# A change to a kernel

A Trainium2 kernel in raw Bass. Each change is traced through the code before it is run; then its result is given, and at the end why.

## The inputs

The reference program's inputs, by name, type and shape:

~~~text
x: float32 [4, 512, 256]
ctx_768: float32 [4, 512, 192]
L0_xattn_Wq: float32 [256, 1024]
L0_xattn_Wk: float32 [192, 1024]
L0_xattn_Wv: float32 [192, 1024]
L0_xattn_Wo: float32 [1024, 256]
L0_xattn_bo: float32 [256]
L0_xattn_q_down: float32 [256, 32]
L0_xattn_q_up: float32 [32, 1024]
L0_xattn_q_alpha: float32 [1]
L0_xattn_k_down: float32 [192, 32]
L0_xattn_k_up: float32 [32, 1024]
L0_xattn_k_alpha: float32 [1]
L0_xattn_v_down: float32 [192, 32]
L0_xattn_v_up: float32 [32, 1024]
L0_xattn_v_alpha: float32 [1]
L0_xattn_o_down: float32 [1024, 32]
L0_xattn_o_up: float32 [32, 256]
L0_xattn_o_alpha: float32 [1]
L0_xattn_Wk_ipa: float32 [192, 1024]
L0_xattn_Wv_ipa: float32 [192, 1024]
L0_ffn_wg1: float32 [256, 64]
L0_ffn_bg1: float32 [64]
L0_ffn_wg2: float32 [64, 8]
L0_ffn_w_in: float32 [8, 256, 512]
L0_ffn_w_out: float32 [8, 512, 256]
L1_xattn_Wq: float32 [256, 512]
L1_xattn_Wk: float32 [192, 512]
L1_xattn_Wv: float32 [192, 512]
L1_xattn_Wout: float32 [512, 256]
L1_xattn_bout: float32 [256]
L1_ffn_w_gate: float32 [1024, 256]
L1_ffn_w_up: float32 [1024, 256]
L1_ffn_w_down: float32 [256, 1024]
~~~

## The kernel

This version passes the check below. Parts that the changes do not touch are left out, as marked.

~~~python
from contextlib import ExitStack
import concourse.bass as bass
from concourse import mybir
F32 = mybir.dt.float32
FR = mybir.dt.float32r
BF16 = mybir.dt.bfloat16
F16 = mybir.dt.float16
I32 = mybir.dt.int32
U32 = mybir.dt.uint32
ALU = mybir.AluOpType
ACT = mybir.ActivationFunctionType
AX = mybir.AxisListType
P = 128
BANK = 512
B, N, D = 4, 512, 256
C = 192
CR = C // 2
QT = N // P
TILES = B * QT
KC = D // P
DH = 64
RANK = 32
EPS = 1e-5
# ... lines 24 to 29 left out
    def __init__(self, sem, per=1, by=None):
        self.sem, self.per, self.by = sem, per, by
# ... lines 32 to 37 left out
class Turn:
    def __init__(self, sem, base):
        self.sem, self.base = sem, base
def turn_of(stats, group, nc, name, total):
    made = stats["turns"].setdefault(group, {})
    if name not in made:
        made[name] = [stats["scope"].enter_context(nc.semaphore(f"{group}_{name}")), 0]
    turn = Turn(made[name][0], made[name][1])
    made[name][1] += total
    return turn
class Chain:
    def __init__(self, eng, sem, start=0):
        self.eng, self.sem, self.n = eng, sem, start
    def link(self, ins, by=0):
        self.n += 1
        ins.then_inc(self.sem, 1)
        self.eng.wait_ge(self.sem, self.n)
def bcast(ap, n):
    p, a = ap.shape
    return ap.rearrange("p (a o) -> p a o", o=1).broadcast_to([p, a, n])
def pool_copy(pool, out, in_, one):
    p, m, n = in_.shape
    return pool.tensor_tensor(out, in_, one[0:p, :].rearrange("p (a o) -> p a o", o=1).broadcast_to([p, m, n]), ALU.mult)
class ExpertWeights:
    E, H, PARTS, EARLY = 8, 512, 16, 10
    def __init__(self, nc, tag, stats, w):
        self.nc, self.tag, self.stats, self.w = nc, tag, stats, w
        self.room = ExitStack()
    def place(self):
        def sem(name):
            return self.stats["scope"].enter_context(self.nc.semaphore(f"{self.tag}_{name}"))
        E, H = self.E, self.H
        W = self.room.enter_context(self.nc.sbuf_tensor(f"{self.tag}_W", [P, E, 4, KC * H], F16))
        self.kinds = [W[:, :, n, :] if n % 2 == 0 else W[:, :, n, :].bitcast(BF16) for n in range(4)]
        self.WIN = [w.rearrange("p e (c n) -> p e c n", n=H) for w in self.kinds[0:2]]
        self.WOUT = [w.rearrange("p e (c n) -> p e c n", n=D) for w in self.kinds[2:4]]
        self.loaded = [sem(f"w_loaded{k}") for k in range(2)]
        self.rest_loaded = [sem(f"w_rest_loaded{k}") for k in range(2)]
        self.hi, self.split, self.split_v = sem("w_hi"), sem("w_split"), sem("w_split_v")
    def part(self, k):
        if k < self.EARLY:
            return k % 2, k // 2
        n = self.PARTS - self.EARLY
        return (k - self.EARLY) // (n // 2), self.EARLY // 2 + (k - self.EARLY) % (n // 2)
    def source(self, which, e):
        return self.w[("w_in", "w_out")[which]][e]
    def load(self, sp, k):
        which, e = self.part(k)
        if k >= 2:
            sp.wait_ge(self.split, 2 * (k - 1))
        src = self.source(which, e)
        sp.dma_start(self.raw[:, k % 2, :].rearrange("p (c n) -> p c n", n=src.shape[2]), src).then_inc(self.loaded[k % 2], 16)
    def half(self, j):
# ... lines 91 to 102 stand in the diff
        n = (self.PARTS - self.EARLY) // 2
        src = self.w[("w_in", "w_out")[which]][self.EARLY // 2:self.E]
        sp.dma_start(rest[:, which * n:(which + 1) * n, :].rearrange("p e (c n) -> p e c n", n=src.shape[3]),
                     src.rearrange("e p c n -> p e c n")).then_inc(self.rest_loaded[which], 16)
    def high(self, a, k, rest):
        which, e = self.part(k)
        a.wait_ge(self.rest_loaded[which], 16)
        a.activation(self.kinds[2 * which][:, e, :], rest[:, k - self.EARLY, :], ACT.Copy).then_inc(self.hi, 1)
    def low(self, v, k, rest):
        which, e = self.part(k)
        v.wait_ge(self.hi, 2 * self.EARLY + k - self.EARLY + 1)
        v.tensor_tensor(self.kinds[2 * which + 1][:, e, :], rest[:, k - self.EARLY, :], self.kinds[2 * which][:, e, :],
# ... lines 115 to 123 stand in the diff
    def place(self):
        def sb(name, shape, dt):
            return self.room.enter_context(self.nc.sbuf_tensor(f"{self.tag}_{name}", shape, dt, side="right"))
# ... lines 127 to 160 stand in the diff
    def round(self, a):
        a.wait_ge(self.scale, 1)
        for k in range(3):
            a.activation(self.raw[k][:, :], self.raw[k][:, :], ACT.Copy, bias=self.MAGIC,
                         scale=self.wr[:, k:k + 1]).then_inc(self.rounded, 1)
    def bound(self, v, k):
        v.wait_ge(self.rounded, k + 1)
        self.ch.link(v.tensor_scalar(self.raw[k][:, :], self.raw[k][:, :], self.MAGIC + 1.0, self.MAGIC - 1.0, ALU.min, ALU.max))
    def write(self, v, k):
        v.tensor_scalar(self.W[k][:, :], self.raw[k][:, :], self.MAGIC, None, ALU.subtract).then_inc(self.ready, 1)
def attention(nc, tag, X, ident, identh, stats, w, ctx_t, heads, ipa, scratch, x_in=None, routed=None, nxt=None, ffn=None):
    HD = heads * DH
    PAIRS = heads // 2
    OC = HD // P
    HALVES = HD // BANK
    U = PAIRS * QT
    G = B * U
    KEYS = N - IPA if ipa else N
    HIPA = heads * IPA
    RING, PRING, PTS, SLOTS, VBANKS = 3, 8, 4, 2, 4
# ... lines 181 to 189 stand in the diff
        at.setdefault(step, []).append((kind, b, k))
    for b in range(B):
        s0 = b * U
        for c in range(1, PAIRS):
            plan(s0 + 4 * c - 4, "q", b, c)
            plan(s0 + 4 * c - 2, "k", b, c)
        if ipa:
            for kt, u in enumerate((5, 7, 17, 19)):
                plan(s0 + u, "v", b, 2 * kt + 1)
            if b + 1 < B:
                for kt, u in enumerate((21, 23, 33, 35)):
                    plan(s0 + u, "v", b + 1, 2 * kt)
            plan(s0 + U + 3, "i", b, 0)
        if b + 1 < B:
            plan(s0 + U - 7, "x", b + 1, 0)
            plan(s0 + U - 5, "x", b + 1, 1)
            plan(s0 + U - 4, "q", b + 1, 0)
            plan(s0 + U - 2, "k", b + 1, 0)
        for half in range(HALVES):
            t0 = s0 + 16 * half + 22
            for qt in range(QT):
                plan(t0 + 2 * qt, "o", b, half * QT + qt)
                plan(t0 + 2 * qt + 3, "y", b, half * QT + qt)
    v_jobs = [("v", 0, 2 * kt) for kt in range(QT)] if ipa else [("v", b, kt) for b in range(B - 1) for kt in range(QT)]
    first = [("x", 0, 0), ("x", 0, 1), ("q", 0, 0), ("k", 0, 0)]
# ... lines 215 to 221 stand in the diff
    NV = len(v_jobs) + len(first)
    outs = [u for u in jobs if u[0] == "o"]
    OUT = {u: n for n, u in enumerate(outs)}
    ctx = ExitStack()
    first_out = ExitStack() if nxt else ctx
    with ctx:
        def sb(name, shape, dt, within=ctx):
            return within.enter_context(nc.sbuf_tensor(f"{tag}_{name}", shape, dt, side="right" if nxt and within is ctx else "left"))
        def sem(name, total):
            return turn_of(stats, "attn", nc, name, total)
        def ipa_sem(name):
            return sem(name, 0) if ipa else None
        def wait(eng, s, n):
            eng.wait_ge(s.sem, s.base + n)
        ps = ctx.enter_context(nc.psum_tensor(f"{tag}_ps", [P, 8, BANK], F32))
        S_BANK, O_BANK, PJ_BANK = 0, 4, 6
        PARTS = (("h", F16), ("l", BF16))
# ... lines 239 to 252 left out
        PT = [sb(f"PT{k}", [P, 2, 2 * QT, P], F16) for k in range(PTS)]
# ... lines 254 to 272 left out
        if nxt:
            first_out.close()
            nxt.place()
            nxt.raw = sb("wraw", [P, 2, nxt.E * P], F32)
        words = PHL[:, :, :, :].rearrange("p r s n -> p (r s n)").bitcast(F32)
        raw = [words[:, s * 2048:s * 2048 + 2 * HD] for s in range(2)]
# ... lines 279 to 297 left out
        w_loaded = [sem(f"w_{n}_loaded", 32 if ipa and n == "o" else 16) for n in WNAMES]
# ... lines 299 to 308 left out
        up_loaded = [ipa_sem(f"up_{n}_loaded") for n in WNAMES]
# ... lines 310 to 328 left out
        pt_loaded = [sem(f"pt_loaded{k}", 16 * TURNS * G // PTS) for k in range(PTS)]
# ... lines 330 to 333 left out
        pj_free = sem("pj_free", len(jobs))
        s_filled = sem("s_filled", G)
        max_ready = sem("max_ready", G)
        p_ready = sem("p_ready", 2 * G)
        pl_ready = sem("pl_ready", 2 * G)
        pv_done = sem("pv_done", G)
        o_rz = sem("o_rz", G // 2)
        o_ready = sem("o_ready", G // 2)
# ... lines 342 to 349 left out
        if ffn:
            ffn.signals()
        ln_links = ctx.enter_context(nc.semaphore(f"{tag}_ln_links"))
        def bank_of(u):
            n = JOB[u]
# ... lines 355 to 357 left out
        def _(sp):
            def weight(name):
                k = WNAMES.index(name)
                if k >= 2 and not (ipa and name == "o"):
                    wait(sp, w_split, k - 1)
                if ipa and name == "o":
                    wait(sp, up_split, 2)
                    for i in range(2):
                        sp.dma_start(late[i].rearrange("p (c n) -> p c n", n=D), w[name][:, 4 * i:4 * i + 4, :]).then_inc(w_loaded[k].sem, 16)
                    return
                sp.dma_start(raw[k % 2].rearrange("p (c n) -> p c n", n=w[name].shape[2]), w[name]).then_inc(w_loaded[k].sem, 16)
            def load_craw(b):
                if b == 1:
                    wait(sp, pj_filled, JOB["x", 0, 1] + 1)
# ... lines 372 to 383 left out
            def load_up(name):
                k = WNAMES.index(name)
                sp.dma_start(up_raw[name], w["up"][name]).then_inc(up_loaded[k].sem, 16)
            if ipa:
# ... lines 388 to 400 left out
                sp.dma_start(X[:, 0:QT, :], x_in[:, 0:QT, :]).then_inc(x_loaded.sem, 16)
                weight("k")
                weight("o")
                sp.dma_start(X[:, QT:TILES, :], x_in[:, QT:TILES, :]).then_inc(x_rest.sem, 16)
# ... lines 405 to 408 left out
                sp.dma_start(scratch["vwo"], VWOT.rearrange("p (c n) -> p c n", n=D)).then_inc(vwo_stored.sem, 16)
                wait(sp, vwo_stored, 16)
                load_vwo(0)
            else:
                weight("v")
# ... lines 414 to 419 stand in the diff
                weight("q")
                load_ct(2)
                load_ct(3)
                weight("o")
                sp.dma_start(bias[:, :], w["bias"]).then_inc(bias_loaded.sem, 16)
                wait(sp, mixed, 2)
                load_parts(1)
            for n in range(G):
                b, u = n // U, n % U
# ... lines 429 to 436 left out
                    sp.dma_start_transpose(out=PT[n % PTS][:, h:h + each, :, :].rearrange("p h k n -> p (h k) n"),
                                           in_=PHL[:, e:e + each, :, :].rearrange("p r s n -> p (r s n)")).then_inc(pt_loaded[n % PTS].sem, 16)
                if ipa and u == 29 and b + 2 < B:
                    wait(sp, pj_filled, JOB["x", b + 1, 1] + 1)
                    wait(sp, ct_stored[b], 16)
# ... lines 442 to 449 stand in the diff
                if ipa and u == 18 and b:
                    wait(sp, pj_filled, JOB["y", b - 1, 2 * QT - 1] + 1)
                    load_vwo(b)
                if n in LOAD_AT:
                    nxt.load(sp, LOAD_AT[n])
        @block.gpsimd
        def _(pool):
# ... lines 457 to 459 left out
            def lower(name):
                k = WNAMES.index(name)
                hi, lo = split_of[name]
                wait(pool, w_hi, k + 1)
                if ipa and name == "o":
                    for i in range(2):
                        c = slice(4 * i, 4 * i + 4)
                        last = pool.tensor_tensor(lo[:, c, :].rearrange("p c n -> p (c n)"), late[i],
                                                  hi[:, c, :].rearrange("p c n -> p (c n)"), ALU.subtract)
                    last.then_inc(w_split.sem, 1)
                    return
                pool.tensor_tensor(lo[:, :, :].rearrange("p c n -> p (c n)"), raw[k % 2],
                                   hi[:, :, :].rearrange("p c n -> p (c n)"), ALU.subtract).then_inc(w_split.sem, 1)
# ... lines 473 to 489 left out
            for n in range(G):
                b, u = n // U, n % U
# ... lines 492 to 498 left out
                if u == 8:
                    wait(pool, bias_loaded, 16)
                    wait(pool, xn_ready, b + 1)
                    xb = X[:, b * QT:(b + 1) * QT, :]
# ... lines 503 to 509 stand in the diff
            def lora(name):
                k = WNAMES.index(name)
                wait(pe, down_split, 1 if k == 0 else 2)
                wait(pe, up_split, k + 1)
# ... lines 514 to 516 left out
                for j in range(4):
# ... lines 518 to 522 left out
                    else:
                        kc, half = j // 2, j % 2
                        last = mm(ps[:, j, :], DS[:, d0 + kc * P:d0 + (kc + 1) * P], US[name][:, half * BANK:(half + 1) * BANK],
                                  start=True, stop=True)
                last.then_inc(lora_ready.sem, 1)
            def bank(u):
                n = JOB[u]
                ahead = VBANKS if n < NV else 2
                if n >= ahead:
                    wait(pe, pj_free, n - ahead + 1)
# ... lines 533 to 538 left out
            def project_v(b, k):
                kt, half = k // HALVES, k % HALVES
# ... lines 541 to 543 left out
                five(bank(("v", b, k)), lambda o, x, kc, s, a, z: mm(
                    o, t[:, x, kt * P:(kt + 1) * P], WV[s][:, kc, half * BANK:(half + 1) * BANK],
# ... lines 546 to 552 left out
            def project_q(b, c):
                if c == 0:
                    wait(pe, pj_free, JOB["x", b, 1] + 1)
# ... lines 556 to 576 left out
            def turn_out(b, k):
                half, qt = k // QT, k % QT
                wait(pe, o_ready, (b * U + 16 * (half + 1)) // 2)
                o = bank(("o", b, k))
                for c in range(4):
                    last = pe.transpose(o[:, c * P:(c + 1) * P], O[:, (b * HALVES + half) % 2, qt, c * P:(c + 1) * P], ident[:, :])
                last.then_inc(pj_filled.sem, 1)
            def project_y(b, k):
                half, qt = k // QT, k % QT
                wait(pe, pj_free, JOB["o", b, k] + 1)
                image = ipa and half == HALVES - 1
# ... lines 588 to 590 left out
                for c in range(4):
                    for n, (i, j) in enumerate(((0, 0), (0, 1), (1, 0))):
                        last = mm(o, OT[i][:, qt % 2, c, :], WO[j][:, 4 * half + c, :], start=(c == 0 and n == 0),
# ... lines 594 to 597 left out
            RUN = {"v": project_v, "x": turn_x, "q": project_q, "k": project_k, "o": turn_out, "y": project_y,
                   "i": lambda b, k: turn_image(b),
                   "s": lambda b, k: ffn.sums(pe, bank(("s", b, k))).then_inc(pj_filled.sem, 1)}
            def scores(n):
                c, qt = n // QT, n % QT
                if qt == 0:
                    wait(pe, pj_free, JOB["k", n // U, c % PAIRS] + 1)
# ... lines 605 to 612 left out
            def weigh(n):
# ... lines 614 to 617 left out
                if ipa and n % 16 == 0:
                    wait(pe, pj_free, JOB["v", b, 2 * (QT - 1) + n // 16 % 2] + 1)
                vh, vl = VH[b % len(VH)], VL[b % len(VH)]
                for h in range(2):
                    m = (2 * (n % 2) + h) * (DH + 1)
                    o = ps[:, O_BANK + n // 2 % 2, m:m + DH + 1]
                    for kt in range(QT):
                        r = slice(0, P - (N - KEYS) if kt == QT - 1 else P)
                        hi, lo = PT[n % PTS][r, h, kt, :], PT[n % PTS][r, h, QT + kt, :]
# ... lines 627 to 691 left out
        def _(a):
            def copy(out, in_, scale=1.0):
                return a.activation(out, in_, ACT.Copy, scale=scale)
            def w_high(name):
                k = WNAMES.index(name)
                if ipa:
                    wait(a, w_ready, k + 1)
                else:
                    wait(a, w_loaded[k], 16)
                hi = split_of[name][0]
                if ipa and name == "o":
                    for i in range(2):
                        last = copy(hi[:, 4 * i:4 * i + 4, :].rearrange("p c n -> p (c n)"), late[i])
                    last.then_inc(w_hi.sem, 1)
                    return
                copy(hi[:, :, :].rearrange("p c n -> p (c n)"), raw[k % 2]).then_inc(w_hi.sem, 1)
# ... lines 708 to 710 left out
            def up_high(name):
                k = WNAMES.index(name)
                wait(a, up_loaded[k], 16)
                copy(US[name], up_raw[name]).then_inc(up_hi.sem, 1)
            def filled(u):
                wait(a, pj_filled, JOB[u] + 1)
                return ps[:, bank_of(u), :]
            def high(u):
                kind, b, k = u
                if kind == "v":
                    kt, half = k // HALVES, k % HALVES
                    if ipa and b:
                        wait(a, pv_done, (b - 1) * U + 16 * half + 16)
                    m = BANK // DH
                    copy(VH[b % len(VH)][:, kt, half * m:(half + 1) * m, 0:DH],
# ... lines 726 to 734 left out
                if kind == "o":
                    n = OUT[u]
                    if n >= 2:
                        kind2, b2, k2 = outs[n - 2]
                        wait(a, pj_filled, JOB["y", b2, k2] + 1)
# ... lines 740 to 775 left out
                high(first[3])
                wait(a, vwo_filled, 1)
                copy(VWOT, ps[0:B * 2 * IPA, 2:6, :].rearrange("p a n -> p (a n)")).then_inc(vwo_copied.sem, 1)
            else:
                w_high("v")
# ... lines 781 to 786 stand in the diff
                for u in v_jobs[6:]:
                    high(u)
                high(first[0])
                high(first[1])
                w_high("o")
                for u in first[2:]:
                    high(u)
            for g in range(G + TAIL):
                if 1 <= g <= G:
# ... lines 796 to 799 left out
                if ipa and g % U == 1 and g > U:
                    b = g // U - 1
                    wait(a, ipa_sub, b + 1)
                    a.activation(SI2[:, b % 2, 0:QT * heads, :], SI2[:, b % 2, 0:QT * heads, :], ACT.Exp).then_inc(ipa_exp.sem, 1)
                if ipa and g % U == 4 and g // U + 1 < B:
# ... lines 805 to 812 stand in the diff
                wait(v, pj_hi, HI[u] + 1)
                return ps[:, bank_of(u), :]
            def merge(name):
                k = WNAMES.index(name)
                wait(v, w_loaded[k], 32 if name == "o" else 16)
# ... lines 818 to 824 left out
                v.scalar_tensor_tensor(out=raw[k % 2], in0=ps[:, 0:4, :].rearrange("p a n -> p (a n)"),
                                       scalar=alr[:, MERGE[name]:MERGE[name] + 1], in1=raw[k % 2], op0=ALU.mult,
                                       op1=ALU.add).then_inc(w_ready.sem, 1)
            def up_low(name):
                k = WNAMES.index(name)
                wait(v, up_hi, k + 1)
                r = slice(RANK, 2 * RANK)
                v.tensor_tensor(US[name][r, :], up_raw[name][r, :], US[name][r, :].bitcast(F32), ALU.subtract).then_inc(up_split.sem, 1)
            def down_low(k, cols):
                wait(v, down_hi, k + 1)
                r = slice(2 * RANK, 3 * RANK)
                v.tensor_tensor(DS[r, cols], down_raw[r, cols], DS[r, cols].bitcast(F32), ALU.subtract).then_inc(down_split.sem, 1)
            def lower(name):
                k = WNAMES.index(name)
                hi, lo = split_of[name]
                wait(v, w_hi, k + 1)
                v.tensor_tensor(lo[:, :, :].rearrange("p c n -> p (c n)"), raw[k % 2],
                                hi[:, :, :].rearrange("p c n -> p (c n)"), ALU.subtract).then_inc(w_split.sem, 1)
            def normalise_x(b):
                if ipa and b:
                    wait(v, ct_split, 2 * b + 2)
                for t in range(QT):
                    n = b * QT + t
                    last = v.tensor_scalar(xn[:, t, :], X[:, n, :], stats["mv"][:, n, 0:1], stats["rstd"][:, n:n + 1],
                                           ALU.subtract, ALU.mult)
                last.then_inc(xn_ready.sem, 1)
            def low(u):
                kind, b, k = u
                if kind == "v":
                    kt, half = k // HALVES, k % HALVES
                    m = BANK // DH
                    i = b % len(VH)
                    v.tensor_tensor(VL[i][:, kt, half * m:(half + 1) * m, :], hi_done(u).rearrange("p (h d) -> p h d", d=DH),
                                    VH[i][:, kt, half * m:(half + 1) * m, 0:DH], ALU.subtract).then_inc(pj_free.sem, 1)
                if kind == "x":
                    v.tensor_tensor(XT[1][:, k, :], hi_done(u), XT[0][:, k, :], ALU.subtract).then_inc(pj_free.sem, 1)
                if kind in "qk":
                    c = b * PAIRS + k
                    T, scale = (Q, SCALE) if kind == "q" else (K, 1.0)
                    v.scalar_tensor_tensor(out=T[:, c % SLOTS, 1, :], in0=hi_done(u), scalar=scale,
                                           in1=T[:, c % SLOTS, 0, :], op0=ALU.mult,
                                           op1=ALU.subtract).then_inc(pj_free.sem, 1)
                if kind == "o":
                    v.tensor_tensor(OT[1][:, k % 2, :, :].rearrange("p c n -> p (c n)"), hi_done(u),
                                    OT[0][:, k % 2, :, :].rearrange("p c n -> p (c n)"),
                                    ALU.subtract).then_inc(pj_free.sem, 1)
                if kind == "y":
                    wait(v, pj_filled, JOB[u] + 1)
                    wait(v, bias_added, b + 1)
                    xt = X[:, b * QT + k % QT, :]
                    v.tensor_tensor(xt, ps[:, bank_of(u), 0:D], xt, ALU.add).then_inc(pj_free.sem, 1)
                if kind == "s":
                    wait(v, pj_filled, JOB[u] + 1)
                    ffn.scales(v, ps[:, bank_of(u), :]).then_inc(pj_free.sem, 1)
                if kind == "i":
                    wait(v, pj_filled, JOB[u] + 1)
                    v.tensor_copy(PIT[:, :], ps[0:DH, bank_of(u), :]).then_inc(pj_free.sem, 1)
            def normalise(j):
                b, c, qp = j // (U // 2), j // 2 % PAIRS, j % 2
# ... lines 884 to 887 left out
                if group >= 2:
                    b2, half = (group - 2) // HALVES, (group - 2) % HALVES
                    wait(v, pj_filled, JOB["o", b2, half * QT + QT - 1] + 1)
# ... lines 891 to 896 left out
            def mix(b, first, last):
                for i in range(first, last):
# ... lines 899 to 904 left out
                    add = v.scalar_tensor_tensor(out=X[:, n, :], in0=yc[:, c, t, :], scalar=stats["gate"][:, c, n:n + 1],
                                                 in1=X[:, n, :], op0=ALU.mult, op1=ALU.add)
                    if t == QT - 1:
                        add.then_inc(mixed.sem, 1)
            def normal(t0, t1, part):
                spare = [stats[k][:, t0:t1] for k in ("ve", "sd", "tmp")] if ipa else [a[:, t0:t1] for a in lt]
                one, two, half_v = spare
                y, tiles = stats["rstd"][:, t0:t1], range(t0, t1)
                if part == 0 and not ipa:
                    wait(v, mixed, t1 // QT * 2)
                if part == 0:
                    for t in tiles:
                        last = v.bn_stats(stats["st"][:, t, :], X[:, t, :])
                    ln.link(last)
                if part == 1:
                    for t in tiles:
                        last = v.bn_aggr(stats["mv"][:, t, :], stats["st"][:, t, :])
                    ln.link(last)
                    ln.link(v.tensor_scalar(one, stats["mv"][:, t0:t1, 1], EPS, None, ALU.add))
                    v.tensor_scalar(half_v, one, -0.5, None, ALU.mult)
                    ln.link(v.tensor_scalar(two.bitcast(I32), one.bitcast(I32), 1, None, ALU.logical_shift_right))
                    ln.link(v.tensor_scalar(y.bitcast(I32), two.bitcast(I32), -1.0, float(0x5F3759DF), ALU.mult, ALU.add))
                if part == 2:
                    for _ in range(3):
                        ln.link(v.tensor_tensor(two, y, y, ALU.mult))
                        ln.link(v.tensor_tensor(one, two, half_v, ALU.mult))
                        ln.link(v.scalar_tensor_tensor(out=y, in0=one, scalar=1.5, in1=y, op0=ALU.add, op1=ALU.mult))
            ln = Chain(v, ln_links)
            if ipa:
                v.memset(VB[:, :, :, :, :], 0.0).then_inc(cleared.sem, 1)
                down_low(0, slice(0, 256))
# ... lines 936 to 939 left out
                v.tensor_tensor(WV[1][:, :, :].rearrange("p c n -> p (c n)"), raw[0],
                                WV[0][:, :, :].rearrange("p c n -> p (c n)"), ALU.subtract).then_inc(w_split.sem, 1)
                up_low("q")
                down_low(1, slice(256, 1792))
# ... lines 944 to 952 left out
                normal(0, QT, 0)
                normal(0, QT, 1)
# ... lines 955 to 957 left out
                for h in range(2):
                    r = slice(h * DH, (h + 1) * DH)
                    last = v.tensor_copy(VB[r, :, :, h, :], ps[r, 7, 0:OC * B * IPA].rearrange("p (c b t) -> p c b t", b=B, t=IPA))
                last.then_inc(ipa_kvc.sem, 1)
                normal(0, QT, 2)
# ... lines 963 to 966 left out
                lower("k")
                low(first[0])
                low(first[1])
                merge("o")
# ... lines 971 to 976 stand in the diff
                    mix(0, 2 * k, 2 * k + 2)
                    low(v_jobs[2 + k])
                for part in range(3):
                    normal(0, QT, part)
# ... lines 981 to 984 left out
            for g in range(G + TAIL + 1):
                for u in at.get(g - 1, []):
                    low(u)
                if g < G:
                    wait(v, s_filled, g + 1)
                    if ipa:
                        i = g % QT * heads + 2 * (g // QT % PAIRS)
                        v.tensor_copy(SI2[:, g // U % 2, i:i + 2, :], ps[:, S_BANK + 2 * (g % 2):S_BANK + 2 * (g % 2) + 2, KEYS:N])
                    v.tensor_reduce(nm[:, g % 4, :], ps[:, S_BANK + 2 * (g % 2):S_BANK + 2 * (g % 2) + 2, 0:KEYS], AX.X,
                                    ALU.max, negate=True).then_inc(max_ready.sem, 1)
                    nb = g // U + 1
                    if ipa and nb < B and g % U in (10, 12, 14):
                        if g == 10:
                            wait(v, x_rest, 16)
                        normal(nb * QT, (nb + 1) * QT, (g % U - 10) // 2)
                    if not ipa:
                        u, half = g % U, g % U // 8
                        if g < 4:
                            mix(1, 2 * g, 2 * g + 2)
                        if half and nb + 1 < B:
                            mix(nb + 1, u - 8, u - 7)
                        if nb < B and u in (4, 5, 6):
                            normal(nb * QT, (nb + 1) * QT, u - 4)
                    if g % U == U - 9 and nb < B:
                        normalise_x(nb)
                if ipa and G <= g < G + B - 1:
                    t0 = (g - G) * QT
                    if g == G:
                        wait(v, pj_free, JOB["y", B - 2, 2 * QT - 1] + 1)
# ... lines 1014 to 1033 stand in the diff
                    v.tensor_reduce(mi[:, :], o, AX.X, ALU.max).then_inc(ipa_max.sem, 1)
                    wait(v, ipa_max, g // U)
                    v.tensor_tensor(o, o, bcast(mi[:, :], IPA), ALU.subtract).then_inc(ipa_sub.sem, 1)
                if ipa and g % U == 2 and g > U:
                    b = g // U - 1
                    o = SI2[:, b % 2, 0:QT * heads, :]
                    wait(v, ipa_exp, b + 1)
                    v.tensor_reduce(mi[:, :], o, AX.X, ALU.add).then_inc(ipa_sum.sem, 1)
# ... lines 1042 to 1045 left out
def mixture(nc, tag, X, identh, stats, w, routed, weights):
    E, H, G = 8, 512, 64
# ... lines 1048 to 1051 left out
    PAIRS, SETS = TILES // 2, 4
    MAGIC = 1.5 * 2 ** 23
    ctx = ExitStack()
    with ctx:
        def sb(name, shape, dt):
            return ctx.enter_context(nc.sbuf_tensor(f"{tag}_{name}", shape, dt))
        def sem(name):
            return ctx.enter_context(nc.semaphore(f"{tag}_{name}"))
# ... lines 1060 to 1065 left out
        raw = sb("raw", [P, weights.PARTS - weights.EARLY, KC * H], F32)
# ... lines 1067 to 1069 left out
        wg1 = sb("wg1", [P, KC, G], F32)
        WG = [sb(f"WG{s}", [P, KC, P], dt) for s, dt in (("h", F16), ("l", BF16))]
        wg2 = sb("wg2", [G, E], F32)
        bg1 = sb("bg1", [G, 1], F32)
        GT = sb("GT", [G, 2, H], F32)
        L = sb("L", [P, TILES, E], F32)
        best = sb("best", [P, TILES, E], F32)
        which = sb("which", [P, TILES, E], U32)
# ... lines 1078 to 1084 left out
        ones = sb("ones", [P, P], BF16)
        before = sb("before", [P, P], BF16)
# ... lines 1087 to 1095 left out
        base = sb("base", [P, E], F32)
# ... lines 1097 to 1229 left out
        def _(pe):
# ... lines 1231 to 1279 left out
            pe.wait_ge(weights.split, 2 * weights.EARLY)
            pe.wait_ge(weights.split_v, weights.PARTS - weights.EARLY)
# ... lines 1282 to 1324 left out
        def _(a):
            def row_high(p):
                a.wait_ge(xn_ready, p + 1)
                a.activation(xhl[:, 2 * p:2 * p + 2, 0, :], xn[:, 2 * p:2 * p + 2, :], ACT.Copy).then_inc(rows_hi, 1)
            def gate_gelu(b):
# ... lines 1330 to 1332 left out
                a.activation(GT[:, b % 2, :], ps[0:G, Z_BANK + b % 2, :], ACT.Gelu, bias=bg1[:, :]).then_inc(g_ready, 1)
# ... lines 1334 to 1347 left out
            def h_high(i):
# ... lines 1349 to 1351 left out
                a.activation(hhl[:, i % HRING, 0, :].bitcast(BF16), hf[:, i % HRING, :], ACT.Copy).then_inc(h_hi, 1)
# ... lines 1353 to 1358 left out
        def _(v):
# ... lines 1360 to 1402 left out
            v.tensor_tensor(WG[1][:, :, 0:G], wg1[:, :, :], WG[0][:, :, 0:G], ALU.subtract).then_inc(wg_split, 1)
# ... lines 1404 to 1508 left out
def bit_ffn(nc, tag, X, stats, w, out):
    H = 1024
# ... lines 1511 to 1513 left out
    COUNT = float(H * D)
# ... lines 1515 to 1520 left out
    with ctx:
        def sb(name, shape, dt):
            return ctx.enter_context(nc.sbuf_tensor(f"{tag}_{name}", shape, dt))
        def sem(name):
            return ctx.enter_context(nc.semaphore(f"{tag}_{name}"))
        pg = ctx.enter_context(nc.psum_tensor(f"{tag}_pg", [P, GU, 2, BANK], F32))
        py = ctx.enter_context(nc.psum_tensor(f"{tag}_py", [P, 2, BANK], F32))
        WG, WU, WD = (a[:, :].rearrange("p (c n) -> p c n", n=n) for a, n in zip(w.W, (H, H, D)))
        ws = w.ws
# ... lines 1530 to 1562 left out
        def _(sp):
# ... lines 1564 to 1573 left out
            def store(t):
                sp.wait_ge(x_added, t + 1)
                sp.dma_start(out[:, t, :], X[:, t, :]).then_inc(stored, 16)
# ... lines 1577 to 1615 left out
        def _(pool):
# ... lines 1617 to 1626 left out
            def h_weigh(t):
                pool.wait_ge(h_scale, t + 1)
                pool.tensor_scalar(hm[:, 3, t:t + 1], hm[:, 2, t:t + 1], ws[:, 2:3], None, ALU.mult).then_inc(h_weight, 1)
# ... lines 1630 to 1648 left out
        def _(a):
            def x_round(t):
# ... lines 1651 to 1654 left out
                a.activation(xr[:, g % 2, t % GRP, :], xn[:, t, :], ACT.Copy, bias=MAGIC,
# ... lines 1656 to 1658 left out
            def silu(t, half):
                u = 2 * t + half
# ... lines 1661 to 1664 left out
            def h_round(t):
# ... lines 1666 to 1668 left out
                a.activation(hs[:, t % 2, :], h[:, t % HB, :, :].rearrange("p a n -> p (a n)"), ACT.Copy, bias=MAGIC,
# ... lines 1670 to 1680 left out
        def _(v):
# ... lines 1682 to 1685 left out
            def last_group():
                tiles = slice(NT - GRP, NT)
                one, two, half_v = (stats[k][:, tiles] for k in ("ve", "sd", "tmp"))
                y = stats["rstd"][:, tiles]
                for t in range(NT - GRP, NT):
                    last = v.bn_stats(stats["st"][:, t, :], X[:, t, :])
# ... lines 1692 to 1695 left out
                xc.link(v.tensor_scalar(one, stats["mv"][:, tiles, 1], EPS, None, ALU.add))
# ... lines 1697 to 1704 left out
            def x_max(g):
                tiles = slice(g * GRP, (g + 1) * GRP)
                v.wait_ge(xn_ready, (g + 1) * GRP)
                xc.link(v.tensor_reduce(xm[:, 0, tiles], xn[:, tiles, :], AX.X, ALU.max, apply_absolute_value=True))
                xc.link(v.tensor_scalar(xm[:, 0, tiles], xm[:, 0, tiles], EPS, None, ALU.max))
                xc.link(v.reciprocal(xm[:, 1, tiles], xm[:, 0, tiles]))
                v.tensor_scalar(xm[:, 1, tiles], xm[:, 1, tiles], QMAX, None, ALU.mult).then_inc(x_scale, 1)
            def x_weights(g):
                tiles = slice(g * GRP, (g + 1) * GRP)
                for k in range(2):
# ... lines 1715 to 1721 stand in the diff
            last_group()
            x_max(1)
            x_weights(1)
            def gate(t, half):
                u = 2 * t + half
# ... lines 1727 to 1729 left out
                v.scalar_tensor_tensor(out=h[:, t % HB, half, :], in0=pg[:, u % GU, 1, :], scalar=xm[:, 3, t:t + 1],
                                       in1=sg[:, u % GU, :], op0=ALU.mult, op1=ALU.mult).then_inc(h_ready, 1)
            def h_max(t):
                v.wait_ge(h_ready, 2 * t + 2)
                one = slice(t, t + 1)
                ch.link(v.tensor_reduce(hm[:, 0, one], h[:, t % HB, :, :], AX.XY, ALU.max, apply_absolute_value=True))
                ch.link(v.tensor_scalar(hm[:, 2, one], hm[:, 0, one], EPS, 1.0 / QMAX, ALU.max, ALU.mult))
                v.reciprocal(hm[:, 1, one], hm[:, 2, one]).then_inc(h_scale, 1)
            def add(t):
                v.wait_ge(y_filled, t + 1)
                v.wait_ge(h_weight, t + 1)
                v.scalar_tensor_tensor(out=X[:, t, :], in0=py[:, t % 2, 0:D], scalar=hm[:, 3, t:t + 1], in1=X[:, t, :],
# ... lines 1742 to 1752 left out
def network(nc, a, out):
    with ExitStack() as ctx:
        def sb(name, shape, dt):
            return ctx.enter_context(nc.sbuf_tensor(name, shape, dt))
        X = sb("X", [P, TILES, D], F32)
        ident = sb("ident", [P, P], F32)
        identh = sb("identh", [P, P], F16)
        stats = {
            "st": sb("ln_st", [P, TILES, 6], F32), "mv": sb("ln_mv", [P, TILES, 2], F32),
            "ve": sb("ln_ve", [P, TILES], F32), "rstd": sb("ln_rstd", [P, TILES], F32), "gate": sb("gate", [P, 2, TILES], F32),
            "one": sb("one", [P, 1], F32),
        }
# ... lines 1765 to 1768 left out
        with nc.Block() as block:
            @block.gpsimd
            def _(pool):
# ... lines 1772 to 1774 left out
                pool.affine_select(out=ident[:, :], in_=ident[:, :], compare_op=ALU.not_equal, fill=1.0, base=0,
# ... lines 1776 to 1781 left out
        def spare(name, shape, dt):
            return [nc.dram_tensor(f"{name}{b}", shape, dt).ap() for b in range(B)]
# ... lines 1784 to 1792 left out
        attention(nc, "A", X, ident, identh, stats, {
# ... lines 1794 to 1797 left out
        }, ctx_t, heads=16, ipa=True, scratch=scratch, x_in=a["x"].rearrange(tiles, p=P), nxt=weights)
        routed = {"parts": nc.dram_tensor("routed_rows", [(4 * TILES + 7) * P, D], F32).ap()}
        with weights.room:
            mixture(nc, "M", X, identh, stats, {
                "wg1": chunks(a["L0_ffn_wg1"], P), "wg2": a["L0_ffn_wg2"], "bg1": a["bg1"],
            }, routed, weights)
        ternary = TernaryWeights(nc, "W", stats, {
# ... lines 1805 to 1849 left out
~~~

## The check

Each version is built for the chip and then run in the instruction-level simulator with its race detector on. The run must end, and the outputs must be finite and agree with the reference within bounds. A version can fail by a data race, a semaphore race, a deadlock, NaN or inf, wrong values, a read of memory that it has not written, or a refusal by the build. The simulator fills memory that was never written with NaN and refuses most reads of bytes that still belong to an earlier tile. The race detector takes semaphore waits and drains, with what follows from them, as order. Queue order serves between TensorE's matmuls and transposes, except in the row-tile case below; on another engine it does not order a compute instruction's write after an earlier compute instruction's read, whatever the distance. It also counts as data races, when nothing orders them, two engines on one PSUM bank and 32-partition quadrant, reads included; two matmuls from different row tiles of one tiling mode into one bank and quadrant; and two Pool instructions in which different Q7 cores both read or both write the same 16 partitions, the cores being counted from each operand's start partition. A wait on an engine's compute instruction covers its earlier compute instructions. Most reads of SBUF or PSUM bytes last written under another tensor's name are refused, padding included.

## Change 1, to the kernel above

~~~diff
--- before.py
+++ after.py
@@ -91,12 +91,10 @@
         which, e = self.part(j // 2)
         c = slice(j % 2 * self.H, (j % 2 + 1) * self.H)
         return self.raw[:, j // 2 % 2, c], self.kinds[2 * which][:, e, c], self.kinds[2 * which + 1][:, e, c]
-    def half_high(self, a, j):
+    def half_split(self, pool, j):
         raw, hi, lo = self.half(j)
-        a.wait_ge(self.loaded[j // 2 % 2], 16 * (j // 4 + 1))
-        a.activation(hi, raw, ACT.Copy).then_inc(self.hi, 1)
-    def half_low(self, pool, j):
-        raw, hi, lo = self.half(j)
+        pool.wait_ge(self.loaded[j // 2 % 2], 16 * (j // 4 + 1))
+        pool.tensor_copy(hi, raw).then_inc(self.hi, 1)
         pool.wait_ge(self.hi, j + 1)
         pool.tensor_tensor(lo, raw, hi, ALU.subtract).then_inc(self.split, 1)
     def load_rest(self, sp, which, rest):
@@ -115,9 +113,7 @@
                         ALU.subtract).then_inc(self.split_v, 1)
 class TernaryWeights:
     COUNT, QMAX, MAGIC = float(D * 1024), 127.0, 1.5 * 2 ** 23
-    LOAD_AT = {24: 0, 28: 1, 32: 2}
-    SUM_AT = (40, 42, 44, 46, 50, 52)
-    SCALE_AT = 55
+    SCALE_AT = 3
     def __init__(self, nc, tag, stats, w):
         self.nc, self.tag, self.stats, self.w = nc, tag, stats, w
         self.room = ExitStack()
@@ -127,34 +123,31 @@
         H = 1024
         self.raw = [sb(f"raw{k}", [P, 2 * H], F32) for k in range(3)]
         self.W = [sb(f"W{n}", [P, 2 * H], BF16) for n in "GUD"]
-        self.ones, self.wsum = sb("ones", [P, P], F32), sb("wsum", [P, 8], F32)
+        self.ones, self.wsum = sb("ones", [P, P], F32), sb("wsum", [P, 4], F32)
         self.ws, self.wr = sb("ws", [P, 4], F32), sb("wr", [P, 4], F32)
     def signals(self):
         def sem(name):
             return self.stats["scope"].enter_context(self.nc.semaphore(f"{self.tag}_{name}"))
-        self.loaded = [turn_of(self.stats, "attn", self.nc, f"w_{n}_loaded", 16) for n in "qkv"]
+        self.loaded = [sem(f"w_loaded{k}") for k in range(3)]
         self.sums_ready, self.scale, self.rounded, self.ready = (sem(f"w_{n}") for n in ("sums_ready", "scale", "rounded", "ready"))
         self.chain = sem("w_chain")
     def load(self, sp, k):
         src = self.w[("gate", "up", "down")[k]]
-        sp.dma_start(self.raw[k][:, :].rearrange("p (c n) -> p c n", n=src.shape[2]), src).then_inc(self.loaded[k].sem, 16)
-    def part_sum(self, v, i):
-        k, n = i // 2, slice(i % 2 * 1024, (i % 2 + 1) * 1024)
-        if i == 0:
-            v.memset(self.ones[:, :], 1.0)
-            v.memset(self.wsum[:, 6:8], 0.0)
-        if i % 2 == 0:
-            v.wait_ge(self.loaded[k].sem, self.loaded[k].base + 16)
-        last = v.tensor_reduce(self.wsum[:, i:i + 1], self.raw[k][:, n], AX.X, ALU.add, apply_absolute_value=True)
-        if i == 5:
-            last.then_inc(self.sums_ready, 1)
+        sp.dma_start(self.raw[k][:, :].rearrange("p (c n) -> p c n", n=src.shape[2]), src).then_inc(self.loaded[k], 16)
+    def clear(self, v):
+        v.memset(self.ones[:, :], 1.0)
+        v.memset(self.wsum[:, 3:4], 0.0).then_inc(self.sums_ready, 1)
+    def magnitudes(self, a):
+        for k in range(3):
+            a.wait_ge(self.loaded[k], 16)
+            last = a.activation(self.W[k][:, :], self.raw[k][:, :], ACT.Abs, accum_out=self.wsum[:, k:k + 1])
+        last.then_inc(self.sums_ready, 1)
     def sums(self, pe, o):
-        pe.wait_ge(self.sums_ready, 1)
-        return pe.matmul(o[:, 0:8], self.ones[:, :], self.wsum[:, :], start=True, stop=True)
+        pe.wait_ge(self.sums_ready, 2)
+        return pe.matmul(o[:, 0:4], self.ones[:, :], self.wsum[:, :], start=True, stop=True)
     def scales(self, v, o):
         self.ch = Chain(v, self.chain)
-        self.ch.link(v.tensor_reduce(self.ws[:, :], o[:, 0:8].rearrange("p (k i) -> p k i", i=2), AX.X, ALU.add))
-        self.ch.link(v.tensor_scalar(self.ws[:, :], self.ws[:, :], 1.0 / self.COUNT, EPS, ALU.mult, ALU.max))
+        self.ch.link(v.tensor_scalar(self.ws[:, :], o[:, 0:4], 1.0 / self.COUNT, EPS, ALU.mult, ALU.max))
         v.reciprocal(self.wr[:, :], self.ws[:, :]).then_inc(self.scale, 1)
         v.wait_ge(self.scale, 1)
         return v.tensor_scalar(self.ws[:, 0:2], self.ws[:, 0:2], 1.0 / self.QMAX, None, ALU.mult)
@@ -181,9 +174,8 @@
     LAG = 4
     TURNS = 2 if ipa else 1
     TAIL = 13 + LAG
-    STATS_AT = (54, 60, G + 1)
     WNAMES = "vqko" if ipa else "vkqo"
-    HALF_AT = [b * U + u for b in range(1, B) for u in (9, 11, 13, 15, 25, 27, 29)][:2 * nxt.EARLY] if nxt else []
+    HALF_AT = [U + 4 * j for j in range(2 * nxt.EARLY)][:2 * nxt.EARLY] if nxt else []
     LOAD_AT = {HALF_AT[max(2 * k - 3, 0)] + (2 if k > 1 else 2 * k - 8): k for k in range(nxt.EARLY)} if nxt else {}
     at = {}
     def plan(step, kind, b, k):
@@ -215,7 +207,7 @@
     if not ipa:
         first = first[:2] + [("v", B - 1, 0), ("v", B - 1, 1)] + first[2:] + [("v", B - 1, 2), ("v", B - 1, 3)]
     if ffn:
-        plan(ffn.SCALE_AT, "s", B - 1, 0)
+        plan(ffn.SCALE_AT, "s", 0, 0)
     jobs = v_jobs + first + [u for s in sorted(at) for u in at[s]]
     JOB = {u: n for n, u in enumerate(jobs)}
     HI = {u: n for n, u in enumerate([u for u in jobs if u[0] not in "iys"])}
@@ -414,6 +406,8 @@
                 load_ct(0)
                 weight("k")
                 load_ct(1)
+                for k in range(3):
+                    ffn.load(sp, k)
                 for s, n in routed["stored"]:
                     sp.wait_ge(s, n)
                 load_parts(0)
@@ -442,8 +436,6 @@
                     load_craw(b + 2)
                 if ipa and u == 12 and b + 1 < B:
                     store_ct(b + 1)
-                if ffn and n in ffn.LOAD_AT:
-                    ffn.load(sp, ffn.LOAD_AT[n])
                 if not ipa and u == 4 and b + 2 < B:
                     wait(sp, mixed, 2 * (b + 2))
                     load_parts(b + 2)
@@ -503,7 +495,7 @@
                     pool.tensor_tensor(xb, xb, bias[:, :].rearrange("p (o n) -> p o n", o=1).broadcast_to([P, QT, D]),
                                        ALU.add).then_inc(bias_added.sem, 1)
                 if n in HALF_AT:
-                    nxt.half_low(pool, HALF_AT.index(n))
+                    nxt.half_split(pool, HALF_AT.index(n))
         @block.tensor
         def _(pe):
             mm = pe.matmul
@@ -781,6 +773,7 @@
                 w_high("k")
                 for u in v_jobs[:6]:
                     high(u)
+                ffn.magnitudes(a)
                 for s, n in routed["stored"]:
                     a.wait_ge(s, n)
                 w_high("q")
@@ -805,8 +798,6 @@
                     ct_high(g // U + 1)
                 if ffn and g == G + 1:
                     ffn.round(a)
-                if g in HALF_AT:
-                    nxt.half_high(a, HALF_AT.index(g))
         @block.vector
         def _(v):
             def hi_done(u):
@@ -971,6 +962,7 @@
                 low(first[2])
                 low(first[3])
             else:
+                ffn.clear(v)
                 for u in v_jobs[:2]:
                     low(u)
                 for k in range(4):
@@ -1014,20 +1006,21 @@
                     normal(t0, t0 + QT, 0)
                 if ipa and G + B - 1 <= g < G + B + 1:
                     normal(0, TILES - QT, g - G - B + 2)
-                if ffn and g in STATS_AT:
-                    done = STATS_AT.index(g)
-                    wait(v, pj_free, JOB["y", done, QT - 1] + 1)
-                    normal(done * QT, (done + 1) * QT, 0)
+                for done in range(B - 1):
+                    if ffn and g == G + 1:
+                        wait(v, pj_free, JOB["y", done, QT - 1] + 1)
+                        normal(done * QT, (done + 1) * QT, 0)
                 if ffn and G + 2 <= g < G + 4:
                     normal(0, TILES - QT, g - G - 1)
+                if ffn and g == G + 4:
+                    ffn.bound(v, 0)
+                    ffn.write(v, 0)
                 if LAG < g < G + LAG + 2 and (g - LAG) % 2 == 0:
                     normalise((g - LAG) // 2 - 1)
-                if ffn and g in ffn.SUM_AT:
-                    ffn.part_sum(v, ffn.SUM_AT.index(g))
-                if ffn and g in (G + 5, G + 10):
-                    ffn.bound(v, (g - G) // 5 - 1)
                 if ffn and g in (G + 8, G + 12):
-                    ffn.write(v, (g - G) // 4 - 2)
+                    ffn.bound(v, (g - G) // 4 - 1)
+                if ffn and g == G + 10:
+                    ffn.write(v, 1)
                 if ipa and g % U == 0 and g:
                     o = SI2[:, (g // U - 1) % 2, 0:QT * heads, :]
                     wait(v, max_ready, g)
@@ -1715,7 +1708,6 @@
                     last = v.tensor_scalar(xm[:, 2 + k, tiles], xm[:, 0, tiles], ws[:, k:k + 1], None, ALU.mult)
                 xc.link(last)
             mean(0, NT - GRP)
-            w.bound(v, 2)
             w.write(v, 2)
             x_max(0)
             x_weights(0)
~~~

### Trace

1. The diff, hunk by hunk.
- `half_split` on Pool replaces ACT `half_high` and Pool `half_low`: `loaded`, `hi`, `split`, the F16/BF16 `kinds`.
- TernaryWeights: `SCALE_AT = 3`, `wsum` [P,4], three own `loaded` semaphores, `clear` on Vector, `magnitudes` on Scalar with `accum_out`, `sums` 4 columns wide and waiting for 2, `scales` without its reduce.
- `HALF_AT = U + 4*j`; `LOAD_AT` follows it. `STATS_AT` is gone.
- The plan of job "s" moves to step 3, key ("s",0,0).
- SP: the three ternary loads move ahead of the `routed["stored"]` waits.
- Pool calls `half_split`. ACT gains `magnitudes` and loses `half_high`.
- Vector: `ffn.clear` at the start; the stats, bound and write steps of the tail move; `w.bound(v, 2)` leaves `bit_ffn`.

2. Expert schedule. Attention A has heads=16, so PAIRS=8, U=32, G=128. HALF_AT is 32, 36, ... 108, all below 128, 20 entries for 20 halves. LOAD_AT: k=0 at 32-8=24, k=1 at 26, k=2 at HALF_AT[1]+2=38, k=3 at 46, k=9 at HALF_AT[15]+2=94. The keys are distinct. `load` waits for `split` at `2 * (k - 1)`: k=2 wants 2, given by j=0,1 at n=32,36; k=3 wants 4, given by j=3 at 44; k=9 wants 16, given by j=15 at 92. Each load follows its releasing half by two steps.

3. Does Pool wait for a load that comes later? j=2 (n=40) wants `loaded[1]` at 16, load at 26. j=4 (n=48) wants `loaded[0]` at 32, load at 38. j=18 (n=104) reads slot 1, threshold 16*5=80, met by k=9 (the fifth load on slot 1) issued at 94. No cycle among these: SP at 94 waits for Pool's step 92, which needs loads up to k=7 only. One load at most is outstanding per slot semaphore, since load k+2 waits for both halves of k.

4. Pool data hazards. `pool.tensor_copy(hi, raw).then_inc(self.hi, 1)` is followed by `pool.wait_ge(self.hi, j + 1)`, then the subtraction reads `hi`. Both operands are SBUF, and the Trainium skill lists `tensor_copy` among GPSIMD's operations. The cores see the same partitions in both instructions. Slices: c is 512 columns of 1024, matching `nxt.E * P` = 1024. `lo` = raw - hi stays right however the copy rounds.

5. `hi` now has two incrementers: Pool for 20, then ACT in the mixture (`high`). `low` waits for 2*10 + k - 10 + 1, i.e. 21 upward. Pool waited on its own count up to 20 inside attention A, and `mixture` is a later call; its threshold can only be reached with all twenty plus ACT's own. The old code had ACT alone, so the ordering comes from the block end between the kernels and from the mixture's own dependence on A. No different increments can stand in for each other.

6. Could Pool's write of W at n=32 hit bytes of the closed `first_out` tensors still in use? The previous first writer came at step 41. The `first_out` tensors themselves are in left-out lines. The printed prologue reads (`lora`, `merge`, `lower`) all precede the main loops, and Pool at n=32 is thirty-two score groups past them. `wraw` is taken with `within` at its default, so side="right", away from `first_out`. Nothing printed conflicts.

7. Ternary loads. Attention B has U=16, G=64 (the old constants 54, 60, 52 fit it), WNAMES="vkqo". SP issues `ffn.load(sp, k)` after `weight("k")`, `load_ct(1)`; no wait inside. Each `loaded[k]` gets one DMA of 16, and ACT waits for 16. The old Turn bases go out with their only users. Three semaphores are added against the 256 on the core, of which some are reserved; the total cannot be formed.

8. The loads, `clear` and `magnitudes` write right-side ternary tensors before the wait on `routed["stored"]`. Do the mixture's row stores still read those bytes? Ternary right side: 3*8192 + 3*4096 + 512 + 16 + 32 = 37424 bytes a partition, the top of about 208 KiB. The store's source buffer and its address are in left-out lines. ACT's wait before `w_high("q")` shows that some later B tensor overlaps a source, or that its order matters there; B's own tensors are on the left. The printed lines do not place a source at the top. This remains open, not shown.

9. `magnitudes`: Abs writes W[k] (BF16 scratch) and accumulates |raw| over 2048 columns into column k. The skill page on activation tables says that the accumulator adds fp32 results, so the BF16 output does not harm the sum. Columns 0 to 2 by ACT, column 3 by Vector: disjoint, all four written. `sums_ready` gets one from each engine and PE waits for 2, the full total, so neither can substitute for the other. The Vector increment on the second memset covers `ones`.

10. Job "s" at step 3. Around it: q,c=1 at 0, k,c=1 at 2, q,c=2 at 4. It fills in job order, and `bank(("s", b, k))` uses key ("s",0,0), which exists. `low` runs it at g=4, waiting for `pj_filled`. HI excludes "s", and `high` is only needed for other kinds. Later `JOB` indices shift by one, but every wait uses JOB. PE waits for ACT magnitudes, queued before ACT's loop, and for SP loads queued before everything that could block on PE. No cycle.

11. `scales`: `ws` = max(o/COUNT, EPS), linked, reciprocal increments `scale`, a wait precedes the in-place multiply. Column 3 becomes EPS, so the reciprocal is finite. The PSUM bank is read by the first instruction, released by the last.

12. ACT `round` at g=G+1 overwrites raw after `scale` >= 1. Does that order the write after ACT's earlier Abs read? `scale` follows `pj_filled`, which follows PE's wait for `sums_ready` = 2, which ACT's last Abs raises. Closed. The later Vector write of W[k] follows `rounded`, hence also the Abs write.

13. Tail. bound 0 and write 0 at G+4; g=G+8 gives 8//4-1=1; G+10 write 1; g=G+12 gives bound 2; `w.write(v, 2)` in `bit_ffn`. Loop end is G+18 exclusive, so all run, each once, with bounds linked. Bound 0 at G+4 waits for ACT's G+1, whose last job up to there (o of b=2 at step 60) is freed by Vector before G. The o jobs of b=3 start at 48+22=70, later. No cycle.

14. Stats: at G+1, batches 0, 1, 2 run part 0. y(2,3) is planned at 32+22+9=63 and freed at g=64=G, before G+1. Parts 1 and 2 at G+2, G+3 cover tiles 0..11, as `bn_stats` wrote them. Moving batches 0 and 1 later only leaves their X final. For A, `ffn` is None.

15. Weighing. No printed line yields a certain fault. The riskiest new access is the early write of ternary `raw` and `W` while row stores may be in flight; that one is placed on the right side but its non-overlap rests on unseen allocations. The in-place `round` is closed by `sums_ready` 2. A pass is the likelier forecast, with a data race at step 8 the main alternative.

Verdict before the run: it passes the check (chance of passing: 69 in 100).

### Result

The version passed the check. It also gave the right result on a Trainium2 chip.

## Why change 1 passed

A near version failed with a semaphore race:

~~~text
SemaphoreRace: Activation (I-18852) waits for semaphore $109 attn_w_v_loaded >= 32, which can be met by SP (I-15573) (incremented it to 32) and also by SP (I-15579) (incremented it to 48): on hardware the wait may pass after either.
~~~

From that version to this one:

~~~diff
--- before.py
+++ after.py
@@ -129,10 +129,10 @@
         def sem(name):
             return self.stats["scope"].enter_context(self.nc.semaphore(f"{self.tag}_{name}"))
-        self.loaded = [turn_of(self.stats, "attn", self.nc, f"w_{n}_loaded", 16) for n in "qkv"]
+        self.loaded = [sem(f"w_loaded{k}") for k in range(3)]
         self.sums_ready, self.scale, self.rounded, self.ready = (sem(f"w_{n}") for n in ("sums_ready", "scale", "rounded", "ready"))
         self.chain = sem("w_chain")
     def load(self, sp, k):
         src = self.w[("gate", "up", "down")[k]]
-        sp.dma_start(self.raw[k][:, :].rearrange("p (c n) -> p c n", n=src.shape[2]), src).then_inc(self.loaded[k].sem, 16)
+        sp.dma_start(self.raw[k][:, :].rearrange("p (c n) -> p c n", n=src.shape[2]), src).then_inc(self.loaded[k], 16)
     def clear(self, v):
         v.memset(self.ones[:, :], 1.0)
@@ -140,5 +140,5 @@
     def magnitudes(self, a):
         for k in range(3):
-            a.wait_ge(self.loaded[k].sem, self.loaded[k].base + 16)
+            a.wait_ge(self.loaded[k], 16)
             last = a.activation(self.W[k][:, :], self.raw[k][:, :], ACT.Abs, accum_out=self.wsum[:, k:k + 1])
         last.then_inc(self.sums_ready, 1)
~~~

The easiest place to break was the early loads. SP now issues `ffn.load(sp, k)` right after `weight("k")` and `load_ct(1)`, before any printed wait that depends on ACT's `w_high("v")`.

In the near version `loaded[2]` was the turn `w_v_loaded`, a counter shared with the attention weights. Attention A takes it to 16, attention B's `weight("v")` to 32, and the load of "down" to 48. ACT's `wait(a, w_loaded[k], 16)` there means >= 32. The message names that wait and both SP increments; I-15573 is likely `weight("v")` and I-15579 likely the load of "down". The rule behind it: an increment that a wait does not count, but that could meet it in place of one that it counts, must be ordered after the wait or after the increments that the wait counts. The load of "down" waits neither for ACT nor for the completion of `weight("v")`, so the count may mix their completions.

This version uses `self.loaded = [sem(f"w_loaded{k}") for k in range(3)]`. Each semaphore has one DMA of 16 and `a.wait_ge(self.loaded[k], 16)`.

The original kernel could share the counter for "v" because its load came at step 32, behind `weight("q")`. That waits for `w_split` 1, which follows `w_hi` 1, which ACT raises after its wait on "v".

The other new order also holds: PE waits for `sums_ready` 2, the sum of one increment from `clear` and one from `magnitudes`.

The trace in hindsight. Step 7 decided this part, with "Each `loaded[k]` gets one DMA of 16". It did not ask what the old shared turns would have done once the loads moved before the loop, so the main hazard was closed by count, not by cause. Steps 9 and 12 close `sums_ready` and the in-place `round` correctly.

A false statement: step 10, "Later `JOB` indices shift by one". Only jobs between the new place at step 3 and the old one at step 55 shift; later ones keep their numbers.

Steps 6 and 8 rested on left-out allocations, and step 13 in part on ACT's left-out loop lines. The pass settles step 8's doubt about the row stores, and step 6's, for the checker. The chip run gave the right result.

To carry over. When a DMA that shares a counting semaphore with another use is moved earlier, check that it still follows every wait on the lower count, or the completion of the increments which that wait counts; otherwise a semaphore of its own, as here, cures it.
